# A change to a kernel

A Trainium2 kernel in raw Bass. Each change is traced through the code before it is run; then its result is given, and at the end why.

## The inputs

From the reference program:

~~~python
kernel_name = 'mk_adj_preln_d4_adj_r2_6800c9'
~~~

The reference program's inputs, by name, type and shape:

~~~text
x: float32 [64, 128, 128]
adj: float32 [64, 128, 128]
nodemask: float32 [64, 128]
L0_gnn_weight: float32 [5, 128, 128]
L0_gnn_w_ih: float32 [384, 128]
L0_gnn_w_hh: float32 [384, 128]
L0_gnn_b_ih: float32 [384]
L0_gnn_b_hh: float32 [384]
L1_gnn_theta: float32 [128, 128]
L1_gnn_W_h: float32 [128, 128]
L1_gnn_W_t: float32 [128, 128]
L1_gnn_b_t: float32 [128]
L2_gnn_W1: float32 [5, 128, 256]
L2_gnn_b1: float32 [5, 256]
L2_gnn_W2: float32 [5, 256, 128]
L2_gnn_b2: float32 [5, 128]
L2_gnn_fusion_w: float32 [5]
L3_gnn_W: float32 [128, 128]
L3_gnn_b: float32 [128]
~~~

## The kernel

This version passes the check below. Parts that the changes do not touch are left out, as marked.

~~~python
import concourse.bass as bass
from concourse import mybir
from contextlib import ExitStack
LN_EPS = 1e-5
QUAD = 4
QUADS = 4
LAYERS = 5
GROUP_RUNS = [[(0, 25)], [(0, 9)], [(0, 1), (9, 15)], [(6, 9), (12, 15)], [(3, 6), (9, 12)]]
GROUP_GRAPHS = [4, 8, 16, 16, 16]
ZONE = 25
def graph_stack(nc, x, adj, nodemask, conv_w, w_ih, w_hh, b_ih, b_hh, theta, W_h, W_t, b_t,
                W1, b1, W2, b2, fusion_w, W3, b3, out):
    f32, f32r = mybir.dt.float32, mybir.dt.float32r
    ALU, ACT, AX = mybir.AluOpType, mybir.ActivationFunctionType, mybir.AxisListType
    B, N, D = x.shape
    RG = QUAD * QUADS
    HALF = RG // 2
    ROUNDS = B // RG
    STEPS = LAYERS * QUADS
    PRODUCED = STEPS + QUADS
    E = W1.shape[2]
    EH = E // 128
    NG = len(GROUP_RUNS)
    SIZE = [sum(b - a for a, b in runs) for runs in GROUP_RUNS]
    TILES = [(g, t * G, G, G * SIZE[g]) for g, G in enumerate(GROUP_GRAPHS) for t in range(RG // G)]
    TILES.sort(key=lambda tile: tile[1] + tile[2])
    NT = len(TILES)
    ctx = ExitStack()
    with ctx:
        ctx.enter_context(nc.allow_non_contiguous_dma("small transposed loads at the start"))
        def sb(name, shape, dt=f32):
            return ctx.enter_context(nc.sbuf_tensor(name, shape, dt))
# ... lines 33 to 51 left out
        x_res = sb("x_res", [128, RG, 128])
# ... lines 53 to 92 left out
        bank = [ctx.enter_context(nc.psum_tensor(f"bank{i}", [128, 512], f32)) for i in range(2)]
        quad_bank = ctx.enter_context(nc.psum_tensor("quad_bank", [128, 4, 512], f32))
        bank += [quad_bank[:, i, :] for i in range(4)]
        bank += [ctx.enter_context(nc.psum_tensor(f"bank{i}", [128, 512], f32)) for i in (6, 7)]
        T_BANK, G_BANK, R_BANK, Z_BANK, H_BANK, I_BANK, A_BANK, B_BANK = bank
        sem = {n: ctx.enter_context(nc.semaphore(n)) for n in (
# ... lines 99 to 115 left out
        for L in range(4):
            for n in ("stats", "mv", "var", "pow", "rstd", "xn", "turned", "h"):
                sem[f"ln{L}_{n}"] = ctx.enter_context(nc.semaphore(f"ln{L}_{n}"))
        def cols(q):
            return slice(q * QUAD, (q + 1) * QUAD)
        def per_graph(t, q):
            return t[:, cols(q)].unsqueeze(2).to_broadcast([128, QUAD, 128])
        def per_quad(t):
            return t[:].unsqueeze(1).to_broadcast([128, QUAD, 128])
        def quad(t):
            return t.rearrange("p (b d) -> p b d", b=QUAD)
        def turns(stages, units=QUADS):
            def turn_of(turn):
                for n in reversed(range(len(stages))):
                    if 0 <= turn - n < units and stages[n]:
                        stages[n](turn - n)
            return [lambda turn=turn: turn_of(turn) for turn in range(units + len(stages) - 1)]
        def pipelined(stages, units=QUADS):
            for turn in turns(stages, units):
                turn()
        def middle_layers(second_layer, turn_zone, grouped):
            begun = {ENDS: (), ENDS + 1: (0,), ENDS + 2: (1,), ENDS + 3: range(2, len(grouped))}
            for t in range(3, ENDS + QUADS):
                second_layer[t]()
                if t >= ENDS:
                    if turn_zone:
                        turn_zone(t - ENDS)
                    for u in begun[t]:
                        grouped[u]()
        def both(first, second):
            def work():
                first()
                second()
            return work
        def pause(engine, passed):
            engine.sem_inc(sem[passed], 1)
        def snap(engine, value):
            return value if isinstance(value, int) else engine.snap(value)
        def every_round(engine, work):
            work(0, False, True)
            with engine.Fori(1, ROUNDS - 1) as r:
                work(r, True, True)
            work(ROUNDS - 1, True, False)
        BLOCK_AT, used = [], [0, 0]
        for _, _, _, n in TILES:
            half = 0 if used[0] + n <= 512 else 1
            BLOCK_AT.append((half, used[half]))
            used[half] += n
        LAST_LAYER_STEPS = 14
        ENDS = 7
        N_EARLY, N_LATE = 8, 13
        row_loads = [(g, t, ra, ca) for g in range(NG) for t in range(RG // GROUP_GRAPHS[g])
                     for ra in range(len(GROUP_RUNS[g])) for ca in range(len(GROUP_RUNS[g]))]
        block = ctx.enter_context(nc.Block())
        @block.sync
        def _(sp):
            def load_adjacency(r):
                for b in range(0, RG, HALF):
                    sp.dma_start(adj_in[:, b:b + HALF], adj[bass.ds(r * RG + b, HALF)].rearrange("b n m -> n b m")
                                 ).then_inc(sem["adj_loaded"], 16)
            def load_rows(r):
# ... lines 177 to 184 left out
            def load_x(r):
                for b in range(0, RG, HALF):
                    sp.dma_start(x_in[:, b:b + HALF], x[bass.ds(r * RG + b, HALF)].rearrange("b n d -> n b d")
                                 ).then_inc(sem["x_loaded"], 16)
# ... lines 189 to 209 left out
            sp.dma_start(b1_sb[:], b1.rearrange("g (k e) -> e g k", k=EH)).then_inc(w, 16)
            def store_round(done):
                for q in range(QUADS):
                    sp.wait_ge(sem["out_ready"], done * QUADS + (q + 1 - QUADS))
                    sp.dma_start(out[bass.ds(done * RG + (q * QUAD - RG), QUAD)].rearrange("b n d -> n b d"),
                                 x_res[:, cols(q), :]).then_inc(sem["stored"], 16)
            def round_of_transfers(r, before, following):
                if following:
                    sp.wait_ge(sem["ln0_xn"], r * QUADS + QUADS)
# ... lines 219 to 230 left out
            every_round(sp, round_of_transfers)
            store_round(ROUNDS)
            sp.wait_ge(sem["stored"], 16 + 16 * QUADS * ROUNDS)
        @block.tensor
        def _(pe):
            def turn_adjacency(r, q):
                dst = (A_BANK, B_BANK)[q % 2]
                pe.wait_ge(sem["adj_loaded"], r * 32 + 32)
                if q >= 2:
                    pe.wait_ge(sem["adjT_ready"], r * QUADS + q - 1)
                for j in range(QUAD):
                    last = nc.tensor.transpose(dst[:, j * 128:(j + 1) * 128], adj_in[:, q * QUAD + j, :], ident[:])
                last.then_inc(sem["adj_turned"], 1)
                if q == QUADS - 1:
                    pe.wait_ge(sem["adj_turned"], r * QUADS + QUADS)
                    pe.sem_inc(sem["adj_in_free"], 1)
            def turn_first_norm(r, q, after_adjacency=True):
                pe.wait_ge(sem["ln0_xn"], r * QUADS + q + 1)
                if q >= 2:
                    pe.wait_ge(sem["h_new"], r * PRODUCED + q - 1)
                elif after_adjacency:
                    pe.wait_ge(sem["adjT_ready"], r * QUADS + (QUADS - 1 + q))
                for j in range(QUAD):
                    last = nc.tensor.transpose((A_BANK, B_BANK)[q % 2][:, j * 128:(j + 1) * 128],
                                               xn0[:, q * QUAD + j, :], ident[:])
                last.then_inc(sem["ln0_turned"], 1)
            def turn_blocks(r):
                pe.wait_ge(sem["adjT_ready"], r * QUADS + QUADS)
                pe.wait_ge(sem["blocks_ready"], r + 1)
                for k, (g, b0, G, n) in enumerate(TILES):
                    half, at = BLOCK_AT[k]
                    last = nc.tensor.transpose((A_BANK, B_BANK)[half][0:n, at:at + n], blocks[0:n, k, 0:n], ident[0:n, 0:n])
                last.then_inc(sem["blocks_turned"], 1)
            def turn_h(new, s):
                pe.wait_ge(sem["h_new"], new)
                for j in range(QUAD):
                    last = nc.tensor.transpose(T_BANK[:, j * 128:(j + 1) * 128], h[s][:, j * 128:(j + 1) * 128], ident[:])
                last.then_inc(sem["h_turned"], 1)
            def aggregate(step, s):
                pe.wait_ge(sem["hn_ready"], step + 1)
                for j in range(QUAD):
                    last = nc.tensor.matmul(G_BANK[:, j * 128:(j + 1) * 128], hn[s % 2][:, j, :],
                                            edge[:, s * QUAD + j, :], start=True, stop=True)
                last.then_inc(sem["g_made"], 1)
            def split_matmul(dst, w_hi, w_lo, m_hi, m_lo, start, stop):
                nc.tensor.matmul(dst[:], w_hi, m_hi, start=start, stop=False)
                nc.tensor.matmul(dst[:], w_lo, m_hi, start=False, stop=False)
                return nc.tensor.matmul(dst[:], w_hi, m_lo, start=False, stop=stop)
            def step_of(steps, new, n, following=True, middle=None):
                s, layer, k = n % QUADS, n // QUADS, n % 2
                if following:
                    turn_h(new + n + 2, (n + 1) % QUADS)
                pe.wait_ge(sem["h_lo_new"], steps + n + 1)
                pe.wait_ge(sem["hb_ready"], steps + n + 1)
                split_matmul(H_BANK, whh_hi[:, 2, :], whh_lo[:, 2, :], h_hi[s][:], h_lo[s][:], True, True).then_inc(sem["gates_h"], 1)
                pe.wait_ge(sem["r_ready"], steps + n + 1)
                split_matmul(R_BANK, whh_hi[:, 0, :], whh_lo[:, 0, :], h_hi[s][:], h_lo[s][:], True, False)
                pe.wait_ge(sem["z_ready"], steps + n + 1)
                split_matmul(Z_BANK, whh_hi[:, 1, :], whh_lo[:, 1, :], h_hi[s][:], h_lo[s][:], True, False)
                if middle:
                    middle()
                pe.wait_ge(sem["g_lo_ready"], steps + n + 1)
                if following:
                    aggregate(steps + n + 1, (n + 1) % QUADS)
                ch, cl = wc_hi[:, layer, :], wc_lo[:, layer, :]
                split_matmul(R_BANK, ch[:, 0:128], cl[:, 0:128], g_hi[k][:], g_lo[k][:], False, True).then_inc(sem["gates_r"], 1)
                pe.wait_ge(sem["pre_ready"], steps + n + 1)
                split_matmul(I_BANK, ch[:, 256:384], cl[:, 256:384], g_hi[k][:], g_lo[k][:], True, True).then_inc(sem["gates_n"], 1)
                split_matmul(Z_BANK, ch[:, 128:256], cl[:, 128:256], g_hi[k][:], g_lo[k][:], False, True).then_inc(sem["gates_z"], 1)
# ... lines 300 to 319 left out
            def last_layer(done):
                middle, after = [None] * STEPS, [None] * STEPS
                def number(q):
                    return done * QUADS + (q + 1 - QUADS)
                def back(q):
                    if q == 0:
                        pe.wait_ge(sem["l2_added"], done * NT)
                    if q >= 2:
                        pe.wait_ge(sem["l2_out"], number(q - 2))
                    for j in range(QUAD):
                        last = nc.tensor.transpose((A_BANK, B_BANK)[q % 2][0:ZONE, j * 128:(j + 1) * 128], fused[:, :, q * QUAD + j], ident[:])
                    last.then_inc(sem["l2_back"], 1)
                def turn(q):
                    pe.wait_ge(sem["ln3_xn"], number(q))
                    if q:
                        pe.wait_ge(sem["ln3_h"], number(q - 1))
                    else:
                        pe.wait_ge(sem["l2_out"], number(QUADS - 1))
                    for j in range(QUAD):
                        last = nc.tensor.transpose(B_BANK[:, j * 128:(j + 1) * 128], xn[:, q * QUAD + j, :], ident[:])
                    last.then_inc(sem["ln3_turned"], 1)
                def linear(q):
                    pe.wait_ge(sem["ln3_h"], number(q))
                    if q:
                        pe.wait_ge(sem["l3_y"], number(q - 1))
                    for j in range(QUAD):
                        nc.tensor.matmul(A_BANK[:, j * 128:(j + 1) * 128], hT[:, q * QUAD + j, :], w3T[:],
                                         start=True, stop=False)
                        last = nc.tensor.matmul(A_BANK[:, j * 128:(j + 1) * 128], top_ones[:], b3_bc[:],
                                                start=False, stop=True)
                    last.then_inc(sem["l3_lin"], 1)
                def aggregate_last(q):
                    if q == 0:
                        pe.wait_ge(sem["adjTI_scaled"], number(QUADS - 1))
                        pe.wait_ge(sem["ln3_h"], number(QUADS - 1))
                    if q == 1:
                        pe.wait_ge(sem["l3_y"], number(QUADS - 1))
                    if q >= 2:
                        pe.wait_ge(sem["l3_scaled"], number(q - 2))
                    pe.wait_ge(sem["l3_y"], number(q))
                    for j in range(QUAD):
                        last = nc.tensor.matmul((B_BANK, A_BANK)[q % 2][:, j * 128:(j + 1) * 128], adjTI[:, q * QUAD + j, :], y[q][:, j, :],
                                                start=True, stop=True)
                    last.then_inc(sem["l3_agg"], 1)
                for q in range(QUADS):
                    after[q] = lambda q=q: back(q)
                    middle[5 + q] = lambda q=q: turn(q)
                    after[6 + q] = lambda q=q: linear(q)
                    after[10 + q] = lambda q=q: aggregate_last(q)
                return middle, after
            def round_of_products(r, before, following):
                quads = snap(pe, r * QUADS)
                def turn_norm(L, q, dst):
                    pe.wait_ge(sem[f"ln{L}_xn"], quads + q + 1)
                    if q:
                        pe.wait_ge(sem[f"ln{L}_h"], quads + q)
                    for j in range(QUAD):
                        last = nc.tensor.transpose(dst[:, j * 128:(j + 1) * 128], xn[:, q * QUAD + j, :], ident[:])
                    last.then_inc(sem[f"ln{L}_turned"], 1)
                def turn_out(q):
                    pe.wait_ge(sem["h_new"], r * PRODUCED + STEPS + q + 1)
                    if q >= 2:
                        pe.wait_ge(sem["l1_x"], quads + q - 1)
# ... lines 383 to 388 left out
                def l1_linear(q):
                    if q == 0:
                        for n in ("r_ready", "z_ready", "hb_ready", "pre_ready"):
                            pe.wait_ge(sem[n], r * STEPS + STEPS + 1)
                        pe.wait_ge(sem["late_weights_loaded"], 16 * N_LATE)
                    pe.wait_ge(sem["ln1_h"], quads + q + 1)
# ... lines 395 to 414 left out
                def l1_aggregate(q):
                    if q == 0:
                        pe.wait_ge(sem["adjT_scaled"], quads + QUADS)
                    else:
                        pe.wait_ge(sem["l1_diff"], quads + q)
                    pe.wait_ge(sem["l1_f_hom"], quads + q + 1)
# ... lines 421 to 424 left out
                second_layer = turns([turn_out, None, lambda q: turn_norm(1, q, T_BANK), l1_linear, l1_aggregate,
                                      None, None, None])
                pe.wait_ge(sem["h_new"], r * PRODUCED + QUADS)
                pe.wait_ge(sem["edge_ready"], quads + QUADS)
                if before:
                    pe.wait_ge(sem["l2_conv2_read"], r * NT)
                turn_h(r * PRODUCED + 1, 0)
                aggregate(r * STEPS, 0)
                middle, after = last_layer(r) if before else ([None] * STEPS, [None] * STEPS)
                if not before:
                    for q in range(QUADS):
                        after[1 + q] = lambda q=q: turn_adjacency(r, q)
                after[15] = lambda: turn_blocks(r)
                after[17:] = second_layer[0:3]
                for k in range(STEPS):
                    step_of(r * STEPS, r * PRODUCED, k, k + 1 < STEPS, middle[k])
                    if after[k]:
                        after[k]()
                def turn_zone(q):
                    pe.wait_ge(sem["ln2_xn"], quads + q + 1)
                    pause(pe, "pe_passed")
                    for j in range(QUAD):
                        b = q * QUAD + j
                        last = nc.tensor.transpose(T_BANK[:, b * ZONE:(b + 1) * ZONE], xn[0:ZONE, b, :],
                                                   ident[0:ZONE, 0:ZONE])
                    last.then_inc(sem["zone_turned"], 1)
                tiles = snap(pe, r * NT)
                def l2_support(k):
                    g, b0, G, n = TILES[k]
                    pe.wait_ge(sem["packed_ready"], tiles + k + 1)
                    nc.tensor.matmul(R_BANK[0:n, 0:E], packed[:, k, 0:n], w1_sb[:, g, :],
                                     start=True, stop=True).then_inc(sem["l2_sup1"], 1)
# ... lines 457 to 490 left out
        def _(act):
# ... lines 492 to 501 left out
            def first_h(r, q):
                act.wait_ge(sem["ln0_turned"], r * QUADS + q + 1)
                nc.scalar.activation(h[q][:], (A_BANK, B_BANK)[q % 2][:], ACT.Copy).then_inc(sem["h_new"], 1)
            def read_adjacency(r, q):
                act.wait_ge(sem["adj_turned"], r * QUADS + q + 1)
                nc.scalar.activation(adjT[:, cols(q), :], quad((A_BANK, B_BANK)[q % 2][:, :]), ACT.Copy
                                     ).then_inc(sem["adjT_ready"], 1)
# ... lines 509 to 517 left out
            def turned_h(step, s):
                act.wait_ge(sem["h_turned"], step + 1)
                nc.scalar.activation(hn[s % 2][:], quad(T_BANK[:, :]), ACT.Copy).then_inc(sem["hn_ready"], 1)
            def aggregate_hi(step, s):
                act.wait_ge(sem["g_made"], step + 1)
                nc.scalar.activation(g_hi[s % 2][:], G_BANK[:], ACT.Copy).then_inc(sem["g_hi_ready"], 1)
            def step_of(steps, n, following=True, early=(), late=()):
                k = n % 2
                act.wait_ge(sem["gates_h"], steps + n + 1)
                nc.scalar.activation(rh[k][:], H_BANK[:], ACT.Identity, bias=bhh[:, 2:3]).then_inc(sem["hb_ready"], 1)
                for piece in early:
                    piece()
                if following:
                    aggregate_hi(steps + n + 1, (n + 1) % QUADS)
                act.wait_ge(sem["gates_r"], steps + n + 1)
                nc.scalar.activation(gr[k][:], R_BANK[:], ACT.Tanh, bias=brz[:, 0:1], scale=0.5).then_inc(sem["r_ready"], 1)
                act.wait_ge(sem["gates_z"], steps + n + 1)
                nc.scalar.activation(gz[k][:], Z_BANK[:], ACT.Tanh, bias=brz[:, 1:2], scale=0.5).then_inc(sem["z_ready"], 1)
                if n + 2 < STEPS:
                    turned_h(steps + n + 2, (n + 2) % QUADS)
                for piece in late:
                    piece()
                act.wait_ge(sem["pre_ready"], steps + n + 2)
                nc.scalar.activation(gn[k][:], pre[k][:], ACT.Tanh, bias=bih[:, 2:3]).then_inc(sem["n_ready"], 1)
# ... lines 542 to 549 left out
            nc.scalar.activation(fexp[:], fw[:], ACT.Exp, bias=fmax[:]).then_inc(sem["fexp_done"], 1)
            def last_layer(done):
                early, late = [()] * STEPS, [()] * STEPS
                def normalise(q, graphs):
                    norm_relu(3, done - 1, q, x_res, xn[:, cols(q), :], graphs=graphs)
                def read_norm(q):
                    act.wait_ge(sem["ln3_turned"], done * QUADS + (q + 1 - QUADS))
                    nc.scalar.activation(hT[:, cols(q), :], quad(B_BANK[:, :]), ACT.Copy).then_inc(sem["ln3_h"], 1)
                def read_linear(q):
                    act.wait_ge(sem["l3_lin"], done * QUADS + (q + 1 - QUADS))
                    nc.scalar.activation(y[q], quad(A_BANK[:, :]), ACT.Copy).then_inc(sem["l3_y"], 1)
                for q in range(QUADS):
                    early[3 + q] += (lambda q=q: normalise(q, range(0, 2)),)
                    late[5 + q] = (lambda q=q: read_norm(q),)
                    early[7 + q] += (lambda q=q: read_linear(q),)
                for q in range(QUADS):
                    late[3 + q] += (lambda q=q: normalise(q, range(2, 4)),)
                return early, late
            def round_of_activations(r, before, following):
                quads = snap(act, r * QUADS)
                def turned_norm(L, q):
                    act.wait_ge(sem[f"ln{L}_turned"], quads + q + 1)
                    nc.scalar.activation(hT[:, cols(q), :], quad(T_BANK[:, :]), ACT.Copy).then_inc(sem[f"ln{L}_h"], 1)
                def l1_read_linear(q):
                    k = q % 2
                    act.wait_ge(sem["l1_hom_lin"], quads + q + 1)
                    if q >= 2:
                        act.wait_ge(sem["l1_mix"], quads + q - 1)
                    nc.scalar.activation(f_hom[:, k, :], R_BANK[:], ACT.Copy).then_inc(sem["l1_f_hom"], 1)
                    act.wait_ge(sem["l1_gate_lin"], quads + q + 1)
                    nc.scalar.activation(gate_th[k][:], Z_BANK[:], ACT.Tanh, scale=0.5).then_inc(sem["l1_gate"], 1)
                def l1_exp(q):
                    k = q % 2
                    act.wait_ge(sem["l1_mix"], quads + q + 1)
                    nc.scalar.activation(neg[k][:], mix[k][:], ACT.Relu, scale=-1.0).then_inc(sem["l1_neg"], 1)
                    act.wait_ge(sem["l1_neg"], quads + q + 1)
                    if q >= 2:
                        act.wait_ge(sem["l1_elu"], quads + q - 1)
                    nc.scalar.activation(ex[k][:], quad(neg[k][:, :]), ACT.Exp, scale=-1.0).then_inc(sem["l1_exp"], 1)
                second_layer = turns([None, lambda q: norm_relu(1, r, q, x_res, xn[:, cols(q), :]),
                                      lambda q: turned_norm(1, q), l1_read_linear, None, l1_exp, None,
                                      lambda q: norm_relu(2, r, q, x_res, xn[:, cols(q), :], ZONE)])
                turned_h(r * STEPS, 0)
                aggregate_hi(r * STEPS, 0)
                turned_h(r * STEPS + 1, 1)
                early, late = last_layer(r) if before else ([()] * STEPS, [()] * STEPS)
                if not before:
# ... lines 597 to 600 left out
                        def norm_graph(q=b // QUAD, j=b % QUAD):
                            norm_relu(0, r + 1, q, x_in, xn0[:, cols(q), :], graphs=[j])
# ... lines 603 to 624 left out
                def read_support(k):
                    n = TILES[k][3]
                    act.wait_ge(sem["l2_sup1"], tiles + k + 1)
                    nc.scalar.activation(sup1[0:n, k % 2, :], R_BANK[0:n, 0:E], ACT.Copy).then_inc(sem["l2_sup1_read"], 1)
# ... lines 629 to 648 left out
        def _(pool):
# ... lines 650 to 655 left out
            nc.gpsimd.memset(ident[:], 0.0).then_inc(sem["cleared"], 1)
            pool.wait_ge(sem["cleared"], 1)
            nc.gpsimd.affine_select(out=top_ones[:], in_=top_ones[:], compare_op=ALU.is_equal, fill=0.0, base=0,
                                    pattern=[[0, 128]], channel_multiplier=1)
            nc.gpsimd.affine_select(out=ident[:], in_=ident[:], compare_op=ALU.not_equal, fill=1.0, base=0,
                                    pattern=[[-1, 128]], channel_multiplier=1).then_inc(sem["consts"], 1)
            pool.wait_ge(sem["consts"], 1)
            pool.sem_inc(sem["stored"], 16)
            for n in ("hb_ready", "r_ready", "z_ready", "pre_ready"):
                pool.sem_inc(sem[n], 1)
            def power(L, r, q):
                c, i = cols(q), 0 if L == 0 else 1
                pool.wait_ge(sem[f"ln{L}_mv"], r * QUADS + q + 1)
                nc.gpsimd.tensor_tensor(var_eps[i][:, c], mv[i][:, c, 1], eps_ln[:, c], ALU.add)
                nc.gpsimd.tensor_tensor(neg_mean[i][:, c], mv[i][:, c, 0], neg_one[:, c], ALU.mult).then_inc(sem[f"ln{L}_var"], 1)
                pool.wait_ge(sem[f"ln{L}_var"], r * QUADS + q + 1)
                nc.gpsimd.tensor_tensor(rstd[i][:, c], var_eps[i][:, c], neg_half[:, c], ALU.pow).then_inc(sem[f"ln{L}_pow"], 1)
                pool.wait_ge(sem[f"ln{L}_pow"], r * QUADS + q + 1)
                nc.gpsimd.tensor_tensor(shift[i][:, c], neg_mean[i][:, c], rstd[i][:, c], ALU.mult).then_inc(sem[f"ln{L}_rstd"], 1)
            def group_power(r):
                pool.wait_ge(sem["group_safe"], r + 1)
                nc.gpsimd.tensor_tensor(deg_pow[:], deg_safe[:], neg_half[:, 0:NT], ALU.pow).then_inc(sem["group_pow"], 1)
            def low_half(new, s):
                pool.wait_ge(sem["h_hi_new"], new + 1)
                nc.gpsimd.tensor_tensor(h_lo[s][:], h[s][:], h_hi[s][:].bitcast(f32), ALU.subtract).then_inc(sem["h_lo_new"], 1)
            for q in range(QUADS):
# ... lines 682 to 684 left out
            def round_of_small_work(r, before, following):
                quads = snap(pool, r * QUADS)
                def mask_of_round():
                    nc.gpsimd.tensor_copy(mask_r[:], mask_all[:, bass.ds(r * RG, RG)]).then_inc(sem["mask_round"], 1)
                def add_identity(q):
                    pool.wait_ge(sem["adjT_ready"], quads + q + 1)
                    nc.gpsimd.tensor_tensor(adjTI[:, cols(q), :], adjT[:, cols(q), :],
                                            per_quad(ident), ALU.add).then_inc(sem["adjTI_made"], 1)
                def second_layer_degrees():
                    pool.wait_ge(sem["degs"], r * QUADS + QUADS)
                    nc.gpsimd.tensor_tensor(degs1[:], deg1[:], eps_deg[:], ALU.add)
                    nc.gpsimd.tensor_scalar(degs3[:], deg3[:], 1.0, 1e-8, ALU.add, ALU.add).then_inc(sem["degs_eps"], 1)
                    pool.wait_ge(sem["degs_eps"], r + 1)
                    nc.gpsimd.tensor_tensor(norm1[:], degs1[:], neg_half[:], ALU.pow).then_inc(sem["norm1_ready"], 1)
                def last_layer_degrees():
                    nc.gpsimd.tensor_tensor(dis[:], degs3[:], neg_half[:], ALU.pow).then_inc(sem["dis_ready"], 1)
                    pool.wait_ge(sem["dis_ready"], r + 1)
                    nc.gpsimd.tensor_tensor(dis_mask[:], dis[:], mask_r[:], ALU.mult).then_inc(sem["norms"], 1)
                def scale_adjT(q):
                    pool.wait_ge(sem["norm1_ready"], r + 1)
                    nc.gpsimd.tensor_tensor(adjT[:, cols(q), :], adjT[:, cols(q), :], per_graph(norm1, q),
                                            ALU.mult).then_inc(sem["adjT_scaled"], 1)
                def scale_adjTI(q):
                    pool.wait_ge(sem["adjTI_made"], quads + q + 1)
                    nc.gpsimd.tensor_tensor(adjTI[:, cols(q), :], adjTI[:, cols(q), :], per_graph(dis, q),
                                            ALU.mult).then_inc(sem["adjTI_scaled"], 1)
                def clear_fused():
                    nc.gpsimd.memset(fused[:], 0.0).then_inc(sem["fused_zero"], 1)
                second_layer = turns([lambda q: power(1, r, q), None, None, None, None, None,
                                      lambda q: power(2, r, q)])
                beside = [()] * STEPS
                for q in range(QUADS):
                    if before:
                        beside[q] = (lambda q=q: power(3, r - 1, q),)
                    if following:
                        beside[4 + q] = (lambda q=q: power(0, r + 1, q),)
                for q in range(QUADS):
                    beside[14 + q // 2] += (lambda q=q: add_identity(q), lambda q=q: scale_adjT(q))
                beside[3] += (lambda: group_power(r),)
                beside[8] = (mask_of_round,)
                beside[9] = (second_layer_degrees,)
                if before:
                    beside[13] = (lambda: pool.wait_ge(sem["out_ready"], r * QUADS),)
                beside[16] = (clear_fused,)
                for k in range(3):
                    beside[17 + k] = (second_layer[k],)
                for k in range(STEPS):
                    if k < STEPS - QUADS:
                        low_half(r * STEPS + (QUADS + k), k % QUADS)
                    for piece in beside[k]:
                        piece()
                for turn in second_layer[3:]:
                    turn()
                last_layer_degrees()
                if following:
                    for q in range(QUADS):
                        low_half(r * STEPS + (STEPS + q), q)
                for q in range(QUADS):
                    scale_adjTI(q)
            every_round(pool, round_of_small_work)
            for q in range(QUADS):
                power(3, ROUNDS - 1, q)
        @block.vector
        def _(dve):
            def graph_stats(L, q, src, parts=128):
                i = 0 if L == 0 else 1
                for j in range(QUAD):
                    last = nc.vector.bn_stats(stats[i][0:parts, q * QUAD + j, :], src[0:parts, q * QUAD + j, :])
                last.then_inc(sem[f"ln{L}_stats"], 1)
            def mean_variance(L, r, q, parts=128):
                i = 0 if L == 0 else 1
                dve.wait_ge(sem[f"ln{L}_stats"], r * QUADS + q + 1)
                pause(dve, "dve_passed")
                for j in range(QUAD):
                    last = nc.vector.bn_aggr(mv[i][0:parts, q * QUAD + j, :], stats[i][0:parts, q * QUAD + j, :])
                last.then_inc(sem[f"ln{L}_mv"], 1)
            def norm_stats(L, r, q, src, parts=128):
                graph_stats(L, q, src, parts)
                mean_variance(L, r, q, parts)
            def edges(r, q):
                if q == 0:
                    dve.wait_ge(sem["adj_loaded"], r * 32 + 32)
                nc.vector.tensor_scalar(edge[:, cols(q), :], adj_in[:, cols(q), :], 0.0, None,
                                        ALU.not_equal).then_inc(sem["edge_ready"], 1)
            def degrees_abs(q):
                nc.vector.tensor_reduce(out=deg1[:, cols(q)], in_=adj_in[:, cols(q), :], op=ALU.add, axis=AX.X,
                                        apply_absolute_value=True)
            def degrees(r, q):
                nc.vector.tensor_reduce(out=deg3[:, cols(q)], in_=adj_in[:, cols(q), :], op=ALU.add, axis=AX.X
                                        ).then_inc(sem["degs"], 1)
                if q == QUADS - 1:
                    dve.wait_ge(sem["degs"], r * QUADS + QUADS)
                    dve.sem_inc(sem["adj_in_free"], 1)
            def group_degrees(r):
                dve.wait_ge(sem["rows_loaded"], (r + 1) * (16 * len(row_loads)))
                for k, (g, b0, G, n) in enumerate(TILES):
                    last = nc.vector.reduce_sum(deg2[0:n, k:k + 1], rows[g][0:n, b0 // G, :], axis=AX.X)
                last.then_inc(sem["group_sum"], 1)
                dve.wait_ge(sem["group_sum"], 3 * r + 1)
                nc.vector.tensor_scalar(deg_zero[:], deg2[:], -1.0, None, ALU.is_equal)
                nc.vector.tensor_scalar(deg_some[:], deg2[:], -1.0, None, ALU.not_equal).then_inc(sem["group_sum"], 1)
                dve.wait_ge(sem["group_sum"], 3 * r + 2)
                nc.vector.scalar_tensor_tensor(deg_safe[:], deg2[:], 1.0, deg_zero[:], ALU.add, ALU.add).then_inc(sem["group_safe"], 1)
            def group_norms(r):
                dve.wait_ge(sem["group_pow"], r + 1)
                nc.vector.tensor_tensor(dinv[:], deg_pow[:], deg_some[:], ALU.mult).then_inc(sem["group_sum"], 1)
                dve.wait_ge(sem["group_sum"], 3 * r + 3)
            def group_blocks(r, half):
                for k, (g, b0, G, n) in list(enumerate(TILES))[(NT // 2) * half:NT // 2 if half == 0 else NT]:
                    m = SIZE[g]
                    last = nc.vector.scalar_tensor_tensor(
                        blocks0[0:n, k, 0:n].rearrange("p (m b) -> p m b", b=G),
                        rows[g][0:n, b0 // G, :].unsqueeze(2).to_broadcast([n, m, G]), dinv[0:n, k:k + 1],
                        gmask[g][0:n, :].unsqueeze(1).to_broadcast([n, m, G]), ALU.mult, ALU.mult)
                last.then_inc(sem["blocks_half"], 1)
            def group_identity(r, half):
                dve.wait_ge(sem["blocks_half"], 2 * r + 1 + half)
                if half:
                    dve.sem_inc(sem["rows_free"], 1)
                for k, (g, b0, G, n) in list(enumerate(TILES))[(NT // 2) * half:NT // 2 if half == 0 else NT]:
                    last = nc.vector.scalar_tensor_tensor(blocks[0:n, k, 0:n], ident[0:n, 0:n], dinv[0:n, k:k + 1],
                                                          blocks0[0:n, k, 0:n], ALU.mult, ALU.add)
                if half:
                    last.then_inc(sem["blocks_ready"], 1)
            def split_h(new, s):
                dve.wait_ge(sem["h_new"], new + 1)
                nc.vector.tensor_copy(h_hi[s][:], h[s][:]).then_inc(sem["h_hi_new"], 1)
            def aggregate_lo(step, s):
                dve.wait_ge(sem["g_hi_ready"], step + 1)
                nc.vector.tensor_tensor(g_lo[s % 2][:], G_BANK[:], g_hi[s % 2][:].bitcast(f32),
                                        ALU.subtract).then_inc(sem["g_lo_ready"], 1)
            def step_of(steps, new, n, following=True, beside=()):
                s, k = n % QUADS, n % 2
                if following:
                    aggregate_lo(steps + n + 1, (n + 1) % QUADS)
                dve.wait_ge(sem["hb_ready"], steps + n + 2)
                dve.wait_ge(sem["r_ready"], steps + n + 2)
                nc.vector.scalar_tensor_tensor(rh[k][:], gr[k][:], 1.0, rh[k][:], ALU.add, ALU.mult
                                               ).then_inc(sem["rh_ready"], 1)
                dve.wait_ge(sem["rh_ready"], steps + n + 1)
                dve.wait_ge(sem["gates_n"], steps + n + 1)
                nc.vector.scalar_tensor_tensor(pre[k][:], rh[k][:], 0.5, I_BANK[:], ALU.mult, ALU.add
                                               ).then_inc(sem["pre_ready"], 1)
                for piece in beside:
                    piece()
                dve.wait_ge(sem["n_ready"], steps + n + 1)
                nc.vector.tensor_tensor(hd[k][:], h[s][:], gn[k][:], ALU.subtract).then_inc(sem["hd_ready"], 1)
                dve.wait_ge(sem["hd_ready"], steps + n + 1)
                dve.wait_ge(sem["z_ready"], steps + n + 2)
                nc.vector.scalar_tensor_tensor(zd[k][:], gz[k][:], 1.0, hd[k][:], ALU.add, ALU.mult).then_inc(sem["zd_ready"], 1)
                dve.wait_ge(sem["zd_ready"], steps + n + 1)
                nc.vector.scalar_tensor_tensor(h[s][:], zd[k][:], 0.5, gn[k][:], ALU.mult, ALU.add).then_inc(sem["h_new"], 1)
                if n < STEPS - QUADS:
                    split_h(new + QUADS + n, s)
# ... lines 839 to 865 left out
            for l in range(LAYERS):
                dve.wait_ge(sem["wc_hi_made"], 1 + l)
                last = nc.vector.tensor_tensor(wc_lo[:, l, :], bank[(0, 1, 6, 7, 2)[l]][:, 0:384],
                                               wc_hi[:, l, :].bitcast(f32), ALU.subtract)
            last.then_inc(sem["setup_done"], 1)
            dve.wait_ge(sem["fexp_done"], 1)
            nc.vector.reduce_sum(fsum[:], fexp[:], axis=AX.X).then_inc(sem["dve_setup"], 1)
            dve.wait_ge(sem["dve_setup"], 2)
            nc.vector.reciprocal(finv[:], fsum[:]).then_inc(sem["dve_setup"], 1)
            dve.wait_ge(sem["dve_setup"], 3)
            nc.vector.tensor_scalar(fshare[:], fexp[:], finv[:], None, ALU.mult)
            def last_layer(done):
                after = [()] * STEPS
                def grouped_residual(q):
                    dve.wait_ge(sem["l2_back"], done * QUADS + (q + 1 - QUADS))
                    nc.vector.tensor_tensor(x_res[0:ZONE, cols(q), :], quad((A_BANK, B_BANK)[q % 2][:, :])[0:ZONE],
                                            x_res[0:ZONE, cols(q), :], ALU.add).then_inc(sem["l2_out"], 1)
                    dve.wait_ge(sem["l2_out"], done * QUADS + (q + 1 - QUADS))
                    norm_stats(3, done - 1, q, x_res)
                def finish(q):
                    dve.wait_ge(sem["l3_agg"], done * QUADS + (q + 1 - QUADS))
                    if q == 0:
                        dve.wait_ge(sem["norms"], done)
                    nc.vector.tensor_tensor(scaled[q % 2], quad((B_BANK, A_BANK)[q % 2][:, :]), per_graph(dis_mask, q),
                                            ALU.mult).then_inc(sem["l3_scaled"], 1)
                    dve.wait_ge(sem["l3_scaled"], done * QUADS + (q + 1 - QUADS))
                    nc.vector.scalar_tensor_tensor(x_res[:, cols(q), :], scaled[q % 2], 0.0, x_res[:, cols(q), :],
                                                   ALU.max, ALU.add).then_inc(sem["out_ready"], 1)
                for q in range(QUADS):
                    after[q] = (lambda q=q: grouped_residual(q),)
                    after[10 + q] = (lambda q=q: finish(q),)
                return after
            def round_of_elementwise(r, before, following):
                quads = snap(dve, r * QUADS)
                def next_stats(q):
                    if q == 0:
                        dve.wait_ge(sem["x_loaded"], r * 32 + 64)
                    graph_stats(0, q, x_in)
                def l1_residual(q):
                    if q == 0:
                        dve.wait_ge(sem["mask_round"], r + 1)
                        dve.wait_ge(sem["x_res_loaded"], r * 32 + 32)
                    dve.wait_ge(sem["l1_turned"], quads + q + 1)
                    src = (A_BANK, B_BANK)[q % 2]
                    for j in range(QUAD):
                        b = q * QUAD + j
                        last = nc.vector.scalar_tensor_tensor(x_res[:, b, :], src[:, j * 128:(j + 1) * 128],
                                                              mask_r[:, b:b + 1], x_res[:, b, :], ALU.mult, ALU.add)
                    last.then_inc(sem["l1_x"], 1)
                    dve.wait_ge(sem["l1_x"], quads + q + 1)
                    norm_stats(1, r, q, x_res)
                def l1_gate(q):
                    k = q % 2
# ... lines 919 to 935 left out
                                                   ).then_inc(sem["l1_mix"], 1)
                def l1_finish(q):
                    k = q % 2
                    dve.wait_ge(sem["l1_exp"], quads + q + 1)
                    nc.vector.scalar_tensor_tensor(gated[k][:], mix[k][:], 0.0, ex[k][:, :, :].rearrange("p b d -> p (b d)"),
                                                   ALU.max, ALU.add).then_inc(sem["l1_elu"], 1)
                    dve.wait_ge(sem["l1_elu"], quads + q + 1)
                    nc.vector.scalar_tensor_tensor(x_res[:, cols(q), :], quad(gated[k][:, :]), -1.0, x_res[:, cols(q), :],
                                                   ALU.add, ALU.add).then_inc(sem["l1_out"], 1)
                    dve.wait_ge(sem["l1_out"], quads + q + 1)
                    norm_stats(2, r, q, x_res, ZONE)
                second_layer = turns([l1_residual, None, None, None, l1_gate, None, l1_finish, None])
                gap, after = [()] * STEPS, last_layer(r) if before else [()] * STEPS
                for q in range(QUADS):
                    if not before:
                        gap[q], after[q] = (lambda q=q: degrees_abs(q),), (lambda q=q: degrees(r, q),)
                    if following:
                        gap[4 + q] = (lambda q=q: next_stats(q),)
                        after[4 + q] += (lambda q=q: mean_variance(0, r + 1, q),)
                gap[2] += (lambda: group_degrees(r),)
                after[6] += (lambda: group_norms(r),)
                gap[7] += (lambda: group_blocks(r, 0),)
                gap[8] += (lambda: group_blocks(r, 1),)
                gap[9] += (lambda: group_identity(r, 0),)
                gap[14] += (lambda: group_identity(r, 1),)
                for k in range(3):
                    after[17 + k] += (second_layer[k],)
                aggregate_lo(r * STEPS, 0)
                for k in range(STEPS):
                    step_of(r * STEPS, r * PRODUCED, k, k + 1 < STEPS, gap[k])
                    for piece in after[k]:
                        piece()
                tiles = snap(dve, r * NT)
                def read_support2(k):
                    n = TILES[k][3]
                    dve.wait_ge(sem["l2_sup2"], tiles + k + 1)
                    nc.vector.tensor_copy(sup2[0:n, k % 2, :], H_BANK[0:n, 0:128]).then_inc(sem["l2_sup2_read"], 1)
                def add_group(k):
# ... lines 974 to 978 left out
                    if k:
                        dve.wait_ge(sem["l2_added"], tiles + k)
                    else:
                        dve.wait_ge(sem["fused_zero"], r + 1)
                    m0 = 0
# ... lines 984 to 988 left out
                        m0 += b - a
                    last.then_inc(sem["l2_added"], 1)
                dve.wait_ge(sem["late_weights_loaded"], 16 * N_LATE)
                grouped = turns([None, None, read_support2, add_group], NT)
                if following:
                    for q in range(QUADS):
                        grouped[2 + q] = both(grouped[2 + q], lambda q=q: edges(r + 1, q))
                        grouped[2 + 2 * q] = both(grouped[2 + 2 * q], lambda q=q: degrees_abs(q))
                        grouped[3 + 2 * q] = both(grouped[3 + 2 * q], lambda q=q: degrees(r + 1, q))
                        grouped[7 + q] = both(grouped[7 + q], lambda q=q: split_h(r * PRODUCED + (PRODUCED + q), q))
                middle_layers(second_layer, None, grouped)
            every_round(dve, round_of_elementwise)
            for pieces in last_layer(ROUNDS):
                for piece in pieces:
                    piece()
_INS = ['x', 'adj', 'nodemask', 'L0_gnn_weight', 'L0_gnn_w_ih', 'L0_gnn_w_hh', 'L0_gnn_b_ih', 'L0_gnn_b_hh',
        'L1_gnn_theta', 'L1_gnn_W_h', 'L1_gnn_W_t', 'L1_gnn_b_t', 'L2_gnn_W1', 'L2_gnn_b1', 'L2_gnn_W2',
        'L2_gnn_b2', 'L2_gnn_fusion_w', 'L3_gnn_W', 'L3_gnn_b']
def kernel(**inputs):
    import numpy as np
    import concourse.bacc as bacc
    from concourse.bass_utils import run_bass_kernel_spmd
    nc = bacc.Bacc("TRN2", target_bir_lowering=False, num_devices=1)
    arrays, args = {}, []
    for name in _INS:
        a = np.ascontiguousarray(inputs[name])
        arrays[f"in_{name}"] = a
        args.append(nc.dram_tensor(f"in_{name}", a.shape, mybir.dt.from_np(a.dtype), kind="ExternalInput").ap())
    shape = tuple(inputs["x"].shape)
    args.append(nc.dram_tensor("out_x", shape, mybir.dt.float32, kind="ExternalOutput").ap())
    graph_stack(nc, *args)
    result = run_bass_kernel_spmd(nc, [arrays], core_ids=[0])
    return result.results[0]["out_x"]
~~~

## The check

Each version is built for the chip and then run in the instruction-level simulator with its race detector on. The run must end, and the outputs must be finite and agree with the reference within bounds. A version can fail by a data race, a semaphore race, a deadlock, NaN or inf, wrong values, a read of memory that it has not written, or a refusal by the build. The simulator fills memory that was never written with NaN and refuses most reads of bytes that still belong to an earlier tile. The race detector takes semaphore waits and drains, with what follows from them, as order. Queue order serves between TensorE's matmuls and transposes, except in the row-tile case below; on another engine it does not order a compute instruction's write after an earlier compute instruction's read, whatever the distance. It also counts as data races, when nothing orders them, two engines on one PSUM bank and 32-partition quadrant, reads included; two matmuls from different row tiles of one tiling mode into one bank and quadrant; and two Pool instructions in which different Q7 cores both read or both write the same 16 partitions, the cores being counted from each operand's start partition. A wait on an engine's compute instruction covers its earlier compute instructions. Most reads of SBUF or PSUM bytes last written under another tensor's name are refused, padding included.

## Change 1, to the kernel above

~~~diff
--- before.py
+++ after.py
@@ -161,7 +161,7 @@
             half = 0 if used[0] + n <= 512 else 1
             BLOCK_AT.append((half, used[half]))
             used[half] += n
-        LAST_LAYER_STEPS = 14
+        LAST_LAYER_STEPS = 15
         ENDS = 7
         N_EARLY, N_LATE = 8, 13
         row_loads = [(g, t, ra, ca) for g in range(NG) for t in range(RG // GROUP_GRAPHS[g])
@@ -363,9 +363,10 @@
                     last.then_inc(sem["l3_agg"], 1)
                 for q in range(QUADS):
                     after[q] = lambda q=q: back(q)
-                    middle[5 + q] = lambda q=q: turn(q)
-                    after[6 + q] = lambda q=q: linear(q)
-                    after[10 + q] = lambda q=q: aggregate_last(q)
+                    middle[6 + q] = lambda q=q: turn(q)
+                    after[7 + q] = lambda q=q: linear(q)
+                for q in range(QUADS):
+                    after[10 + q] = both(after[10], lambda: aggregate_last(0)) if q == 0 else lambda q=q: aggregate_last(q)
                 return middle, after
             def round_of_products(r, before, following):
                 quads = snap(pe, r * QUADS)
@@ -559,11 +560,11 @@
                     act.wait_ge(sem["l3_lin"], done * QUADS + (q + 1 - QUADS))
                     nc.scalar.activation(y[q], quad(A_BANK[:, :]), ACT.Copy).then_inc(sem["l3_y"], 1)
                 for q in range(QUADS):
-                    early[3 + q] += (lambda q=q: normalise(q, range(0, 2)),)
-                    late[5 + q] = (lambda q=q: read_norm(q),)
-                    early[7 + q] += (lambda q=q: read_linear(q),)
+                    early[4 + q] += (lambda q=q: normalise(q, range(0, 2)),)
+                    late[6 + q] = (lambda q=q: read_norm(q),)
+                    early[8 + q] += (lambda q=q: read_linear(q),)
                 for q in range(QUADS):
-                    late[3 + q] += (lambda q=q: normalise(q, range(2, 4)),)
+                    late[4 + q] += (lambda q=q: normalise(q, range(2, 4)),)
                 return early, late
             def round_of_activations(r, before, following):
                 quads = snap(act, r * QUADS)
@@ -715,17 +716,17 @@
                 beside = [()] * STEPS
                 for q in range(QUADS):
                     if before:
-                        beside[q] = (lambda q=q: power(3, r - 1, q),)
+                        beside[2 + q] += (lambda q=q: power(3, r - 1, q),)
                     if following:
-                        beside[4 + q] = (lambda q=q: power(0, r + 1, q),)
+                        beside[5 + q] += (lambda q=q: power(0, r + 1, q),)
                 for q in range(QUADS):
-                    beside[14 + q // 2] += (lambda q=q: add_identity(q), lambda q=q: scale_adjT(q))
-                beside[3] += (lambda: group_power(r),)
-                beside[8] = (mask_of_round,)
-                beside[9] = (second_layer_degrees,)
+                    beside[15 + q // 2] += (lambda q=q: add_identity(q), lambda q=q: scale_adjT(q))
+                beside[7] += (lambda: group_power(r),)
+                beside[8] += (mask_of_round,)
+                beside[9] += (second_layer_degrees,)
                 if before:
-                    beside[13] = (lambda: pool.wait_ge(sem["out_ready"], r * QUADS),)
-                beside[16] = (clear_fused,)
+                    beside[14] = (lambda: pool.wait_ge(sem["out_ready"], r * QUADS),)
+                beside[16] += (clear_fused,)
                 for k in range(3):
                     beside[17 + k] = (second_layer[k],)
                 for k in range(STEPS):
@@ -875,26 +876,31 @@
             dve.wait_ge(sem["dve_setup"], 3)
             nc.vector.tensor_scalar(fshare[:], fexp[:], finv[:], None, ALU.mult)
             def last_layer(done):
-                after = [()] * STEPS
+                gap, after = [()] * STEPS, [()] * STEPS
                 def grouped_residual(q):
                     dve.wait_ge(sem["l2_back"], done * QUADS + (q + 1 - QUADS))
                     nc.vector.tensor_tensor(x_res[0:ZONE, cols(q), :], quad((A_BANK, B_BANK)[q % 2][:, :])[0:ZONE],
                                             x_res[0:ZONE, cols(q), :], ALU.add).then_inc(sem["l2_out"], 1)
+                def stats_of(q):
                     dve.wait_ge(sem["l2_out"], done * QUADS + (q + 1 - QUADS))
-                    norm_stats(3, done - 1, q, x_res)
-                def finish(q):
+                    graph_stats(3, q, x_res)
+                def scale(q):
                     dve.wait_ge(sem["l3_agg"], done * QUADS + (q + 1 - QUADS))
                     if q == 0:
                         dve.wait_ge(sem["norms"], done)
                     nc.vector.tensor_tensor(scaled[q % 2], quad((B_BANK, A_BANK)[q % 2][:, :]), per_graph(dis_mask, q),
                                             ALU.mult).then_inc(sem["l3_scaled"], 1)
+                def finish(q):
                     dve.wait_ge(sem["l3_scaled"], done * QUADS + (q + 1 - QUADS))
                     nc.vector.scalar_tensor_tensor(x_res[:, cols(q), :], scaled[q % 2], 0.0, x_res[:, cols(q), :],
                                                    ALU.max, ALU.add).then_inc(sem["out_ready"], 1)
                 for q in range(QUADS):
-                    after[q] = (lambda q=q: grouped_residual(q),)
-                    after[10 + q] = (lambda q=q: finish(q),)
-                return after
+                    gap[2 + q] += (lambda q=q: mean_variance(3, done - 1, q),)
+                    gap[1 + q] += (lambda q=q: grouped_residual(q),)
+                    after[1 + q] += (lambda q=q: stats_of(q),)
+                    gap[11 + q] += (lambda q=q: scale(q),)
+                    after[11 + q] += (lambda q=q: finish(q),)
+                return gap, after
             def round_of_elementwise(r, before, following):
                 quads = snap(dve, r * QUADS)
                 def next_stats(q):
@@ -945,19 +951,18 @@
                     dve.wait_ge(sem["l1_out"], quads + q + 1)
                     norm_stats(2, r, q, x_res, ZONE)
                 second_layer = turns([l1_residual, None, None, None, l1_gate, None, l1_finish, None])
-                gap, after = [()] * STEPS, last_layer(r) if before else [()] * STEPS
+                gap, after = last_layer(r) if before else ([()] * STEPS, [()] * STEPS)
                 for q in range(QUADS):
                     if not before:
                         gap[q], after[q] = (lambda q=q: degrees_abs(q),), (lambda q=q: degrees(r, q),)
                     if following:
-                        gap[4 + q] = (lambda q=q: next_stats(q),)
-                        after[4 + q] += (lambda q=q: mean_variance(0, r + 1, q),)
-                gap[2] += (lambda: group_degrees(r),)
-                after[6] += (lambda: group_norms(r),)
-                gap[7] += (lambda: group_blocks(r, 0),)
-                gap[8] += (lambda: group_blocks(r, 1),)
-                gap[9] += (lambda: group_identity(r, 0),)
-                gap[14] += (lambda: group_identity(r, 1),)
+                        gap[5 + q] += (lambda q=q: next_stats(q),)
+                        after[5 + q] += (lambda q=q: mean_variance(0, r + 1, q),)
+                after[6] += (lambda: group_degrees(r),)
+                after[8] += (lambda: group_norms(r),)
+                for half in range(2):
+                    gap[9 + half] += (lambda half=half: group_blocks(r, half),)
+                    after[9 + half] += (lambda half=half: group_identity(r, half),)
                 for k in range(3):
                     after[17 + k] += (second_layer[k],)
                 aggregate_lo(r * STEPS, 0)
@@ -998,8 +1003,9 @@
                         grouped[7 + q] = both(grouped[7 + q], lambda q=q: split_h(r * PRODUCED + (PRODUCED + q), q))
                 middle_layers(second_layer, None, grouped)
             every_round(dve, round_of_elementwise)
-            for pieces in last_layer(ROUNDS):
-                for piece in pieces:
+            gap, after = last_layer(ROUNDS)
+            for k in range(LAST_LAYER_STEPS):
+                for piece in gap[k] + after[k]:
                     piece()
 _INS = ['x', 'adj', 'nodemask', 'L0_gnn_weight', 'L0_gnn_w_ih', 'L0_gnn_w_hh', 'L0_gnn_b_ih', 'L0_gnn_b_hh',
         'L1_gnn_theta', 'L1_gnn_W_h', 'L1_gnn_W_t', 'L1_gnn_b_t', 'L2_gnn_W1', 'L2_gnn_b1', 'L2_gnn_W2',
~~~

### Trace

1. The hunks, in order.
- `LAST_LAYER_STEPS` goes from 14 to 15. Its printed use is the closing DVE loop.
- PE `last_layer`: `turn` moves to `middle[6 + q]` and `linear` to `after[7 + q]`. `aggregate_last` stays at `after[10 + q]`, with q = 0 joined to `linear(3)`. Banks A and B; `ln3_*`, `l3_*`.
- ACT `last_layer`: all its pieces move one step later (`xn`, `hT`, `y`).
- Pool: `power(3)` moves to 2+q, `power(0)` to 5+q, the adjTI work to 15 and 16, `group_power` to 7, and the `out_ready` wait to 14.
- DVE `last_layer`: split into residual `gap[1+q]`, stats `after[1+q]`, mean `gap[2+q]`, scale `gap[11+q]`, finish `after[11+q]`.
- DVE group work: degrees to `after[6]`, norms to `after[8]`, blocks to `gap[9]` and `gap[10]`, identity to `after[9]` and `after[10]` (the second half was at `gap[14]`). `next_stats` moves to 5+q.
- The closing loop runs `gap[k] + after[k]` for k < 15, which includes `finish(3)` at 14.

2. Does the back transposition still meet its residual? PE `back(0)` is at `after[0]` and DVE `grouped_residual(0)` at `gap[1]`. `back(2)` at `after[2]` waits `l2_out` number(0), which comes from DVE step 1. `back(3)` at `after[3]` waits number(1), from `gap[2]`. DVE `gap[4]` waits `back(3)`, and PE step 3 needs no DVE step past 2. There is no cycle here.

3. Order inside the DVE lists: `gap[2]` holds `mean_variance(0)`, then `grouped_residual(1)`. Stats(0) is at `after[1]`, and the mean waits `ln3_stats`. `gap[5]` holds mean(3), then `next_stats(0)`. Each mean follows its own stats.

4. Pool order: `beside[5]` becomes `power(0, r+1, 0)` followed by `power(3, r-1, 3)`, because the q loop appends q = 0 first. The former waits `ln0_mv` from DVE `after[5]`. The consumer of the latter, ACT `normalise(3)`, is at `early[7]`. DVE step 5 needs ACT only through step 5, so this drains. Where ACT places `norm_graph` is left out, so the later `power(0)` cannot be fully judged.

5. The ln3 chain: `normalise` is at `early[4+q]` and `late[4+q]`, and PE `turn(q)` at `middle[6+q]`. ACT `read_norm(q)` is at `late[6+q]`, after `gates_z` of that step, which PE issues after `middle`. `linear(q)` at `after[7+q]` waits `l3_y` number(q-1), made at ACT `early[7+q]`, whose `gates_h` PE has already issued in the same step. `linear(3)` at `after[10]` needs `early[10]`. This closes.

6. `aggregate_last(0)` writes B_BANK after `ln3_h` number(3), the last read of B. `aggregate_last(1)` writes A_BANK after `l3_y` number(3), made at ACT `early[11]`. `aggregate_last(2)` waits `l3_scaled` number(0), from DVE `gap[11]`. `aggregate_last(3)` at `after[13]` waits number(1), from `gap[12]`. These starts are clean.

7. The `scaled[q % 2]` buffers: `scale(2)` overwrites what `finish(0)` reads. In the rounds, DVE's own `rh_ready` waits of steps 12 and 13 cover that read. In the closing loop, the `l3_scaled` number(1) wait in `finish(1)` does.

8. Group work: `group_sum` still counts 3r+1, 3r+2, 3r+3. `group_power` on Pool step 7 waits `group_safe` from DVE `after[6]`, and `group_norms` at `after[8]` waits `group_pow`. `blocks_half` is waited as 2r+1 at `after[9]` and 2r+2 at `after[10]`. The counts agree.

9. `blocks_ready` is now incremented at DVE `after[10]`. Before, it came at `gap[14]`, after `finish(3)` at `after[13]`. What else depended on that position? PE `turn_blocks` at `after[15]` waits only `adjT_ready` and `blocks_ready`, then transposes into `(A_BANK, B_BANK)[half][0:n, at:at + n]`. `BLOCK_AT` starts in half 0, so A_BANK is written. The last reader of A_BANK is `scale(3)`: `(B_BANK, A_BANK)[3 % 2]` is A_BANK, read whole at DVE `gap[14]`. Formerly the `blocks_ready` wait covered that read, since a wait on an engine's compute instruction covers its earlier compute instructions. Now it reaches only DVE step 10.

10. Can some other wait of PE up to `after[15]` cover DVE `gap[14]`? Take each wait of PE step n = 15.
- `pre_ready` ≥ steps+16: Pool seeds the semaphore with 1, so this is met by the `pre` of DVE step 14. That instruction is issued just before `for piece in beside`, hence before `scale(3)`.
- `g_lo_ready` ≥ steps+16: made by `aggregate_lo(steps+15)` at the head of DVE step 14. Earlier still.
- `turn_h` waits `h_new` ≥ r·24+17: four are made ahead and the seventeenth is from step 12.
- `h_lo_new` ≥ steps+16: Pool step 11.
- `hb_ready`, `r_ready`, `z_ready` ≥ steps+16, seeded with 1: ACT step 14. The printed ACT waits before those instructions are on PE results. ACT's `pre_ready` wait at steps+16 again reaches only the `pre` of step 14.
- `hn_ready` ≥ steps+17: ACT `turned_h` after PE's own `turn_h`.

None reaches `gap[14]`. The only increments after `scale(3)` that could are `l3_scaled` number(3), `hd_ready`, `h_new` of step 14 and `out_ready`. PE waits on none of these at a high enough value before `turn_blocks`. Pool's `out_ready` wait at `beside[14]` reaches PE through no wait before `after[15]`. The ACT pieces left out could in principle add an edge, but nothing printed does.

11. The footprint: `scale(3)` reads 128 partitions and 512 columns of A_BANK, and a block of `GROUP_GRAPHS[0]` = 4 graphs of 25 occupies 100 partitions there. This is one bank with shared quadrants, on two engines. The Trainium skill's PSUM page says that such simultaneous access is not arbitrated and raises a collision. The write would also replace data not yet scaled. `scale(2)` on B_BANK at `gap[13]` is safe, because it precedes the `pre` of step 14.

12. The remaining places: Pool `add_identity` at 15 follows the `out_ready` wait at 14, which covers `aggregate_last(3)`'s read of `adjTI`. `clear_fused` at 16 is later still. No hang shows in the printed lines.

13. Weighing: the unordered pair is DVE `scale(3)` reading A_BANK against PE `turn_blocks` writing it, in every round with `before` true. It follows from the waits rather than from timing, so a detector that follows waits should report it. The unseen `norm_graph` placement is only a possible hang. The forecast is a data race on the PSUM bank.

Verdict before the run: it fails with a data race (chance of passing: 8 in 100).

### Result

The version failed with a data race.

~~~text
PsumBankConflict: PSUM bank conflict (core 0): PE WRITE(bank6) and the earlier DVE READ(bank6) both use PSUM bank 6, partitions 0-31, and nothing orders them: the earlier instruction is DVE instruction #628 and engine PE is only synchronized with DVE instructions through #627.
Prior Instruction I-7341 : DVE TensorTensor wait:S[l3_agg]>=R[DVE_tmp_6870] out=[dt.float32@packed_set+512:[[1152, 128], [1, 512]]] in=[dt.float32@bank6_set:[[512, 128], [1, 512]], dt.float32@dis_mask_set+12:[[16, 128], [1, 4], [0, 128]]] op=AluOpType.mult  update:S[l3_scaled]++1
Current Instruction I-2148 :  PE Matmult wait:S[blocks_ready]>=R[PE_tmp_2145] out=[dt.float32@bank6_set:[[512, 100], [1, 100]]] in=[dt.float32@ident_set:[[128, 100], [1, 100]], dt.float32@blocks_set:[[1152, 100], [1, 100]]] start_tensor_calc=True stop_tensor_calc=True is_transpose=True tile_size=(128, 128) tile_position=(0, 0) 
~~~

## Trying a fix

Steps 9 and 10 found this fault: DVE #628, updating `l3_scaled`, is `scale(3)`; PE I-2148, waiting on `blocks_ready`, is `turn_blocks` on bank6, synchronized only through #627. PE needs `l3_scaled` at `r * QUADS` immediately beforehand; the moved work can stay.

~~~diff
--- before.py
+++ after.py
@@ -437,4 +437,6 @@
                         after[1 + q] = lambda q=q: turn_adjacency(r, q)
                 after[15] = lambda: turn_blocks(r)
+                if before:
+                    after[15] = both(lambda: pe.wait_ge(sem["l3_scaled"], r * QUADS), after[15])
                 after[17:] = second_layer[0:3]
                 for k in range(STEPS):
~~~

With `done` equal to `r`, `scale(3)` brings `l3_scaled` to `4 * r`, so the wait orders both banks' last-layer reads before the transposes. No hang follows: `aggregate_last(3)` precedes it at `after[13]`, and DVE step 14 needs nothing from PE past step 15. Later increments need PE results issued after the wait. The remaining risk is a hidden fault in later steps or the left-out `norm_graph` placement. Chance of passing: 80 in 100.

The patched version passed the check.

The run confirms that the `l3_scaled` wait closes the bank conflict and that no later fault was hidden, in the simulator only, as the patched version was not run on a chip. The patch cures the fault and keeps every move of the change. It gives up only the overlap of `turn_blocks` with `scale(3)`, which the bank never allowed. The printed code shows no second place to mend. The forecast's `norm_graph` doubt rested on left-out lines.

## Why change 1 failed

The deciding rule is in the check: two engines on one PSUM bank and quadrant need an order, reads included. Before the change, the second `group_identity` stood at `gap[14]`, behind `finish(3)` and its read of A_BANK at `after[13]`, so `blocks_ready` covered that read. The PSUM page gives no arbitration, a collision error and wrong data, so a chip would be exposed too. The transposes could also replace columns not yet scaled (not run).

The trace in hindsight. Steps 9 and 10 decided it: the lost cover of `blocks_ready`, then the search of PE's other waits.

Step 10 has one false list: "The only increments after `scale(3)` that could are `l3_scaled` number(3), `hd_ready`, `h_new` of step 14 and `out_ready`". Step 14 also raises `zd_ready` and `h_hi_new` there, and DVE step 15 raises more. PE's `h_lo_new` wait at steps+16 reaches only Pool step 11, so the conclusion stands.

Step 4's `norm_graph` doubt and step 10's unseen ACT pieces rested on left-out lines. The message settles the latter. The patched version keeps the Pool order and does not hang in the simulator.

To carry over. When work that raises a semaphore is moved earlier on its engine, list the earlier instructions that the waiter was covered against through it, here a PSUM bank's last reader, and check that the same wait at its new place, or another wait, still reaches each one that conflicts with what the waiter does next.
